# A change to a kernel

A Trainium2 kernel in raw Bass. Each change is traced through the code before it is run; then its result is given, and at the end why.

## The kernel

This version passes the check below. Parts that the changes do not touch are left out, as marked.

~~~python
from contextlib import ExitStack
import numpy as np
import concourse.bass as bass
from concourse import mybir
F32 = mybir.dt.float32
F32R = mybir.dt.float32r
BF16 = mybir.dt.bfloat16
I32 = mybir.dt.int32
ALU = mybir.AluOpType
ACT = mybir.ActivationFunctionType
AX_X = mybir.AxisListType.X
P = 128
# ... lines 13 to 21 left out
IDX_H, IDX_D, TOPK = 16, 128, 128
SCALE0 = float(NOPE + ROPE) ** -0.5
THETA = 10000.0
PROJ = Q_RANK + KV_RANK + ROPE + IDX_D + IDX_H
G0 = 4
NG0 = H0 // G0
# ... lines 28 to 30 left out
NKV, HD, REP = 8, 128, 4
# ... lines 32 to 44 left out
                0.7229568362236023, 1.0], np.float32)
NF4_BOUNDS = (NF4[:-1] + NF4[1:]) * np.float32(0.5)
# ... lines 47 to 53 stand in the diff
    pass
def passes(pe, out, pairs, start=True, stop=True):
# ... lines 56 to 63 left out
class Norm:
    def __init__(self, c, ctx, name):
        self.c = c
        nc = c.nc
        sem = lambda n: c.sem(f"{name}_{n}")
# ... lines 69 to 72 left out
        sb = lambda n, s, d=F32: ctx.enter_context(nc.sbuf_tensor(f"{name}_{n}", s, d))
# ... lines 74 to 76 left out
    def vector(self, dve, after=lambda t: None):
        c, nc = self.c, self.c.nc
        for t in range(TT):
            nc.vector.bn_stats(self.stats[:, t, :], c.X[:, t, :]).then_inc(self.stats_done, 1)
        for t in range(TT):
            dve.wait_ge(self.stats_done, t + 1)
            nc.vector.bn_aggr(self.mv[:, t, :], self.stats[:, t, :]).then_inc(self.stats_chain, 1)
        dve.wait_ge(self.stats_chain, TT)
        ve, std, r0, a, rstd = (self.tmp[:, i, :] for i in range(5))
        nc.vector.tensor_scalar(ve, self.mv[:, :, 1], EPS, None, ALU.add).then_inc(self.var_ready, 1)
        dve.wait_ge(self.std_ready, 1)
        newton(nc, dve, self.rstd_chain, ve, std, r0, a, rstd)
        for t in range(TT):
            if t >= 2:
                dve.wait_ge(self.z_turned, t - 1)
            nc.vector.tensor_scalar(self.z[:, t % 2, :], c.X[:, t, :], self.mv[:, t, 0:1], rstd[:, t:t + 1],
                                    ALU.subtract, ALU.mult).then_inc(self.z_ready, 1)
            if t:
                self.low(dve, t - 1)
                after(t - 1)
        self.low(dve, TT - 1)
        after(TT - 1)
# ... lines 99 to 131 left out
def setup(c):
    nc = c.nc
    with ExitStack() as ctx:
        sb = lambda n, s, d=F32: ctx.enter_context(nc.sbuf_tensor(n, s, d))
        w_raw, la, lb, lw = sb("w_raw", [P, KT, D]), sb("lora_a", [P, D]), sb("lora_b", [P, D]), sb("lora_w", [P, 1])
        loaded, ident_made, scaled, merged = c.sem("su_loaded"), c.sem("su_ident"), c.sem("su_scaled"), c.sem("su_mm")
        summed, kept = c.sem("su_summed"), c.sem("su_kept")
        x_loaded = c.sem("su_x")
        with nc.Block() as block:
            @block.sync
            def _(sp):
                sp.dma_start(la[:, :], c.ins["lora_a"]).then_inc(loaded, 16)
                sp.dma_start(lb[:, :], c.ins["lora_b"]).then_inc(loaded, 16)
                sp.dma_start(lw[:, :], c.ins["lora_w"].unsqueeze(1).broadcast_to([LORA_N, LORA_R]).unsqueeze(2)
                             ).then_inc(loaded, 16)
                sp.dma_start(w_raw[:, :, :], c.ins["w0"].rearrange("(k p) n -> p k n", p=P)).then_inc(loaded, 16)
                sp.dma_start(c.X[:, :, :], c.ins["x"].rearrange("(t p) n -> p t n", p=P)).then_inc(x_loaded, 16)
                sp.dma_start(c.nf_bias[:, :], c.ins["nf_bias"].partition_broadcast(P)).then_inc(x_loaded, 16)
# ... lines 150 to 163 left out
            def _(dve):
                dve.wait_ge(loaded, 64)
# ... lines 166 to 171 left out
            def _(pe):
                pe.wait_ge(scaled, 1)
                for k in range(KT):
# ... lines 175 to 228 stand in the diff
                                              self.acc[:, j, :], ALU.min, ALU.add).then_inc(self.stepped, 1)
# ... lines 230 to 240 stand in the diff
        dve.wait_ge(self.prepared, n(1, 3))
        nc.vector.tensor_scalar(self.safe[:, :], self.amax[:, b, :], 1e-37, None, ALU.max).then_inc(self.prepared, 1)
        dve.wait_ge(self.prepared, n(2, 3))
# ... lines 244 to 250 stand in the diff
        wide = self.amax[:, j, :].unsqueeze(2).broadcast_to([P, NF_W // QB, QB])
        acc = self.blocks(self.acc[:, j, :])
        dve.wait_ge(self.stepped, g.count(self.SLOTS, self.STEPS * (j + 1) + self.RING))
        nc.vector.tensor_tensor(acc, acc, wide, ALU.mult).then_inc(self.finished, 1)
def turn_weights(c):
    nc = c.nc
    with ExitStack() as ctx:
        sb = lambda n, s, d=F32: ctx.enter_context(nc.sbuf_tensor(n, s, d))
        rows, w3c, out = sb("tw_rows", [P, 2, D]), sb("tw_w3", [P, KT, P]), sb("tw_out", [P, 3, D])
        loaded, turned, copied, stored = c.sem("tw_loaded"), c.sem("tw_turned"), c.sem("tw_copied"), c.sem("tw_stored")
        with nc.Block() as block:
            @block.sync
            def _(sp):
                def load(i):
                    sp.wait_ge(turned, i + 1)
                    w12 = c.dq[:, NF_W:NF_W + NF_W3].rearrange("p (m n) -> p m n", m=2)
                    sp.dma_start(rows[:, :, :], w12[:, :, bass.ds(i * D, D)]).then_inc(loaded, 16)
                    for k in range(KT):
                        sp.dma_start(w3c[:, k, :], c.dq[:, bass.ds(i * P + (NF_W + NF_W3 + k * FH), P)]
                                     ).then_inc(loaded, 16)
                def keep(i):
                    sp.wait_ge(copied, i * 3 + 3)
                    sp.dma_start(c.wd[bass.ds(i, 1), :, :].rearrange("o p n -> (o p) n"),
                                 out[:, :, :].rearrange("p m n -> p (m n)")).then_inc(stored, 16)
                sp.sem_inc(stored, 16)
                load(0)
                with sp.Fori(0, FC - 1) as i:
                    load(i + 1)
                    keep(i)
                keep(FC - 1)
                sp.wait_ge(stored, 16 * FC + 16)
            @block.tensor
            def _(pe):
                pe.sem_inc(turned, 1)
                with pe.Fori(0, FC) as i:
                    pe.wait_ge(loaded, i * 80 + 80)
                    pe.wait_ge(stored, i * 16 + 16)
# ... lines 288 to 293 left out
            def _(act):
                with act.Fori(0, FC) as i:
                    act.wait_ge(turned, i + 2)
                    act.wait_ge(stored, i * 16 + 16)
# ... lines 298 to 300 left out
            def _(dve):
                with dve.Fori(0, FC) as i:
                    dve.wait_ge(turned, i + 2)
                    dve.wait_ge(stored, i * 16 + 16)
                    nc.vector.tensor_copy(out[:, 2, :].rearrange("p (t q e) -> p t e q", t=2, e=2),
                                          c.bank(2).rearrange("p (t e q) -> p t e q", t=2, e=2)).then_inc(copied, 1)
def ffn0(c, name, beside=None):
    nc = c.nc
    with ExitStack() as ctx:
        norm = Norm(c, ctx, name)
        product, biased, added = c.sem(f"{name}_product"), c.sem(f"{name}_biased"), c.sem(f"{name}_added")
        sb = lambda n, s, d=F32: ctx.enter_context(nc.sbuf_tensor(f"{name}_{n}", s, d))
# ... lines 313 to 315 left out
        job = beside(c, ctx) if beside else None
        with nc.Block() as block:
            @block.sync
            def _(sp):
                sp.dma_start(w[:, :, :], c.w0.rearrange("(k p) n -> p k n", p=P)).then_inc(w_loaded, 16)
                sp.dma_start(bias[:, :], c.ins["bias"].partition_broadcast(P)).then_inc(bias_loaded, 16)
# ... lines 322 to 369 left out
def ffn1(c, name):
    nc = c.nc
    HALF = T // 2
    with ExitStack() as ctx:
        norm = Norm(c, ctx, name)
        sb = lambda n, s, d=F32: ctx.enter_context(nc.sbuf_tensor(f"{name}_{n}", s, d))
# ... lines 376 to 379 left out
        sem = lambda n: c.sem(f"{name}_{n}")
# ... lines 381 to 389 left out
        def chunks(eng, f, half):
# ... lines 391 to 396 left out
        def ahead(first, eng, second, first_end=None, second_end=None):
# ... lines 398 to 407 left out
        with nc.Block() as block:
            @block.sync
            def _(sp):
                def load(n, par, half):
                    src = c.wd[bass.ds(n - half * FC, 1), :, :].rearrange("o p (m n) -> (o p) m n", m=3)
                    sp.wait_ge(in_lo, n + 1)
                    sp.dma_start(raw[:, par, 0:2, :], src[:, 0:2, :]).then_inc(in_loaded[par], 16)
                    sp.wait_ge(out_lo, n + 1)
                    sp.dma_start(raw[:, par, 2, :], src[:, 2, :]).then_inc(out_loaded[par], 16)
# ... lines 417 to 472 left out
            def _(act):
# ... lines 474 to 477 left out
                def in_high(n, par, nth):
                    act.wait_ge(in_loaded[par], nth * 16 + 16)
                    act.wait_ge(gated, n + 1)
                    nc.scalar.activation(wh[:, par, 0:2, :], raw[:, par, 0:2, :], ACT.Copy).then_inc(in_hi, 1)
                def out_high(n, par, nth):
                    act.wait_ge(out_loaded[par], nth * 16 + 16)
# ... lines 484 to 521 left out
def latents(c):
    nc = c.nc
    with ExitStack() as ctx:
        norm = Norm(c, ctx, "lt_norm")
        sb = lambda n, s, d=F32: ctx.enter_context(nc.sbuf_tensor(f"lt_{n}", s, d))
        sem = lambda n: c.sem(f"lt_{n}")
# ... lines 528 to 535 left out
        turned_part, u_ready, u_turned, u_hi, u_lo = sem("part"), sem("u"), sem("u_turned"), sem("u_hi"), sem("u_lo")
        v_base, v_hi, iw_done = sem("v"), sem("v_hi"), sem("iw")
        KV0, KP0, IK0, IW0 = Q_RANK, Q_RANK + KV_RANK, Q_RANK + KV_RANK + ROPE, PROJ - IDX_H
        with nc.Block() as block:
# ... lines 540 to 551 left out
            def _(sp):
                sp.dma_start(w[:, :, :], c.ins["proj"].rearrange("(k p) n -> p k n", p=P)).then_inc(w_loaded, 16)
                sp.dma_start(qw[:, :], c.ins["q_norm"].partition_broadcast(P)).then_inc(tables, 16)
                sp.dma_start(kw[:, :], c.ins["kv_norm"].partition_broadcast(P)).then_inc(tables, 16)
                sp.dma_start(cos[:, :, :], c.ins["key_cos"].rearrange("(h p) n -> p h n", p=P)).then_inc(tables, 16)
                sp.dma_start(sin[:, :, :], c.ins["key_sin"].rearrange("(h p) n -> p h n", p=P)).then_inc(tables, 16)
# ... lines 558 to 609 left out
            def _(dve):
# ... lines 611 to 623 left out
                nc.vector.tensor_scalar(c.IW[:, :, :], pj[:, :, IW0:PROJ], float(IDX_H) ** -0.5, float(IDX_D) ** -0.5,
# ... lines 625 to 663 left out
def indexer(c):
    nc = c.nc
    with ExitStack() as ctx:
        sb = lambda n, s, d=F32: ctx.enter_context(nc.sbuf_tensor(f"ix_{n}", s, d))
        sem = lambda n: c.sem(f"ix_{n}")
# ... lines 669 to 674 left out
        loaded = [sem("loaded0"), sem("loaded1")]
        w_hi, w_lo, q_done, q_hi, q_lo = ( sem("w_hi"), sem("w_lo"), sem("q"), sem("q_hi"),
                                                  sem("q_lo"))
# ... lines 678 to 688 stand in the diff
                def load(n, par, nth):
                    sp.wait_ge(w_lo, n + 1)
                    sp.dma_start(raw[:, par, :, :], c.ins["idx_wq"].rearrange("(k p) n -> p k n", p=P)
                                 [:, :, bass.ds(n * IDX_D, IDX_D)]).then_inc(loaded[par], 16)
                heads(sp, load)
            @block.gpsimd
            def _(pool):
# ... lines 696 to 700 left out
                def w_low(n, par, nth):
# ... lines 702 to 704 left out
                heads(pool, w_low)
                pool.wait_ge(summed, IDX_H * B + 2 * B)
# ... lines 707 to 709 left out
            def _(pe):
                pe.sem_inc(q_done, 2)
                def head(n, par):
                    pe.wait_ge(w_lo, n + 3)
                    pe.wait_ge(q_lo, n + 1)
                    pairs = []
                    for k in range(KT):
                        z = [x[:, k, :].rearrange("p (b s) -> p b s", b=B)[:, :, P:S] for x in (c.ZH, c.ZL)]
                        pairs += three(wh[:, par, k, :], wl[:, par, k, :], *z)
                    passes(pe, c.bank(par), pairs).then_inc(q_done, 1)
                def score_of(n, par):
                    pe.wait_ge(q_lo, n + 3)
                    pe.wait_ge(relued, n + 1)
                    for b in range(B):
                        q = [x[:, par, b * P:(b + 1) * P] for x in (qh, ql)]
                        k = [x[:, b * S:(b + 1) * S] for x in (c.IKH, c.IKL)]
# ... lines 726 to 732 stand in the diff
                def head(n, par, nth):
                    act.wait_ge(loaded[par], nth * 16 + 16)
                    act.wait_ge(q_done, n + 1)
                    nc.scalar.activation(wh[:, par, :, :], raw[:, par, :, :], ACT.Copy).then_inc(w_hi, 1)
                    act.wait_ge(q_done, n + 3)
                    act.wait_ge(scored, n + 1)
                    nc.scalar.activation(qh[:, par, :], c.bank(par), ACT.Copy).then_inc(q_hi, 1)
                    act.wait_ge(scored, n + 3)
# ... lines 741 to 747 stand in the diff
                dve.sem_inc(scored, 2)
                dve.sem_inc(summed, 2 * B)
                nc.vector.memset(score[:, :, :], 0.0).then_inc(found_zero := sem("score_zero"), 1)
                dve.wait_ge(found_zero, 1)
                def head(n, par, nth):
                    dve.wait_ge(q_hi, n + 1)
                    dve.wait_ge(scored, n + 1)
                    nc.vector.tensor_tensor(ql[:, par, :], c.bank(par), f32(qh[:, par, :]), ALU.subtract).then_inc(q_lo, 1)
                    dve.wait_ge(relued, n + 3)
                    for b in range(B):
                        dve.wait_ge(summed, n * B + (B + 1 + b))
# ... lines 759 to 765 stand in the diff
                dve.sem_inc(replaced, B)
                with dve.Fori(0, TOPK // 8) as r:
# ... lines 768 to 781 left out
def attention0(c):
# ... lines 783 to 785 left out
    NQ = 2 * G0
    HALF = T // 2
    with ExitStack() as ctx:
        sb = lambda n, s, d=F32: ctx.enter_context(nc.sbuf_tensor(f"a0_{n}", s, d))
        sem = lambda n: c.sem(f"a0_{n}")
# ... lines 791 to 813 left out
        tables, loaded, absorbed, values_in = sem("tables"), sem("loaded"), sem("absorbed"), sem("values")
# ... lines 815 to 820 left out
                                                      sem("o_lo"))
        projected, added, w_part = sem("projected"), sem("added"), sem("w_part")
# ... lines 823 to 831 stand in the diff
            def _(sp):
                sp.dma_start(cosq[pe_rows, :], c.ins["query_cos"]).then_inc(tables, 16)
                sp.dma_start(sinq[pe_rows, :], c.ins["query_sin"]).then_inc(tables, 16)
                with sp.Fori(0, NG0) as g:
# ... lines 836 to 838 left out
                    sp.dma_start(raw[:, :], c.ins["group0"][bass.ds(g, 1), :, :].rearrange("o p n -> (o p) n")
                                 ).then_inc(loaded, 16)
            @block.gpsimd
            def _(pool):
# ... lines 843 to 845 left out
                with pool.Fori(0, NG0) as g:
                    for k in range(NQ):
                        n, par = g * NQ + k, k % 2
# ... lines 849 to 860 left out
                    pool.wait_ge(q_full, g * NQ + (NQ + 2))
# ... lines 862 to 867 left out
            def _(pe):
# ... lines 869 to 874 left out
                def scores(g, u):
                    (b, pr) = place(u)
                    n = g * NU + u
                    if b == 0:
                        pe.wait_ge(q_lo, g * NQ + (2 + NQ // NPR * (pr + 1)))
                    if u < 2:
                        for read in (q_plain, q_cos, q_swap):
                            pe.wait_ge(read, g * NQ + NQ)
# ... lines 883 to 922 left out
                with pe.Fori(0, NG0) as g:
                    pe.wait_ge(loaded, g * 16 + 16)
# ... lines 925 to 936 left out
                    for k in range(NQ):
# ... lines 938 to 941 left out
                        if k >= 4:
                            pe.wait_ge(q_cos, g * NQ + (k - 3))
                            pe.wait_ge(q_swap, g * NQ + (k - 3))
                            pe.wait_ge(q_plain, g * NQ + (k - 3))
# ... lines 946 to 967 left out
            @block.scalar
            def _(act):
# ... lines 970 to 976 stand in the diff
                    act.wait_ge(q_prod, g * NQ + 1)
                    absw = PR.rearrange("p (h c n) -> p h c n", h=G0, c=2)
                    for part, src in ((slice(0, 64), absw), (slice(64, 128), qpe)):
                        nc.scalar.activation(w1h[:, :, part], src[:, :, 0, :], ACT.Copy).then_inc(w_hi, 1)
                        nc.scalar.activation(w2[0:64, :, part], src[0:64, :, 1, :], ACT.Copy).then_inc(w_hi, 1)
                        nc.scalar.activation(w2t[64:128, :, part], src[64:128, :, 1, :], ACT.Copy).then_inc(w_hi, 1)
# ... lines 983 to 986 left out
                    def q_high(k):
                        act.wait_ge(q_full, g * NQ + (k + 3))
                        act.wait_ge(q_plain, g * NQ + (k + 1))
# ... lines 990 to 994 left out
                    for k in range(NQ):
                        act.wait_ge(q_prod, g * NQ + (k + 2))
                        act.wait_ge(q_lo, g * NQ + (k + 1))
                        nc.scalar.activation(qf[0:64, k % 2, :], slot((k + 2) % 4)[0:64, :], ACT.Copy, scale=SCALE0
                                             ).then_inc(q_plain, 1)
# ... lines 1000 to 1006 stand in the diff
                        act.wait_ge(maxed, n + 1)
                        act.wait_ge(turned, n + 1)
# ... lines 1009 to 1027 left out
                    for u in range(NU):
# ... lines 1029 to 1037 left out
                        if u:
                            r_copy(u - 1)
# ... lines 1040 to 1053 stand in the diff
                dve.sem_inc(q_lo, 2)
                dve.sem_inc(w_part, 1)
                dve.sem_inc(recd, 2)
                dve.sem_inc(pt_lo, 1)
# ... lines 1058 to 1064 stand in the diff
                    dve.wait_ge(w_hi, g * 6 + 6)
                    for part, src in ((slice(0, 64), absw), (slice(64, 128), qpe)):
                        nc.vector.tensor_tensor(w1l[:, :, part], src[:, :, 0, :], f32(w1h[:, :, part]), ALU.subtract
                                                ).then_inc(raw_read, 1)
                        last = nc.vector.tensor_tensor(w2[64:128, :, part], src[64:128, :, 1, :],
                                                       f32(w2t[64:128, :, part]), ALU.subtract)
# ... lines 1071 to 1077 left out
                    def q_low(k):
                        h, half = k // 2, k % 2
                        toks = slice(half * HALF, (half + 1) * HALF)
                        dve.wait_ge(q_hi, g * NQ + (k + 1))
                        nc.vector.tensor_tensor(ql[:, h, toks], qf[:, k % 2, :], f32(qh[:, h, toks]), ALU.subtract
                                                ).then_inc(q_lo, 1)
                    for k in range(NQ):
                        n, par = g * NQ + k, k % 2
# ... lines 1086 to 1091 left out
                                                ).then_inc(q_cos, 1)
                        nc.vector.stream_shuffle(sw[pe_rows, par, :], bank[pe_rows, :], SWAP16).then_inc(q_swap, 1)
# ... lines 1094 to 1102 stand in the diff
                        dve.wait_ge(scored, n + 2)
                        dve.wait_ge(exped, n * 4 + 4)
# ... lines 1105 to 1113 left out
                    for u in range(NU):
# ... lines 1115 to 1126 left out
                        nc.vector.tensor_tensor(flat(p0l[:, s, :, :]), PT0, flat(f32(p0h[:, s, :, :])), ALU.subtract
                                                ).then_inc(pt_lo, 1)
# ... lines 1129 to 1147 stand in the diff
    def copy(sp):
        sp.dma_start(idx[:, :], c.ins["block_idx"].unsqueeze(0)).then_inc(listed, 16)
        sp.wait_ge(listed, 16)
        with sp.Fori(0, NSEL) as i:
            blk = sp.value_load(idx[0:1, bass.ds(i, 1)], min_val=0, max_val=NBLK - 1)
            for src, dst in ((c.ins["k_cache"], c.ks), (c.ins["v_cache"], c.vs)):
                sp.dma_start(dst[bass.ds(i * BLOCK, BLOCK), :],
                             src[bass.ds(blk, 1), :, :].rearrange("o r n -> (o r) n")).then_inc(copied, 16)
        sp.wait_ge(copied, 32 * NSEL)
    return copy
class Group:
    def __init__(self, i, off):
        self.i, self.off = i, off
    def count(self, per, more):
        const = self.off * per + more
        return const if self.i is None else self.i * per + const
    def later(self, n=1):
        return Group(self.i, self.off + n)
    def row(self):
        return self.count(1, 0)
    def is_(self, n):
        return self.i is None and self.off == n
def at_least(eng, sem, value):
    if not isinstance(value, int) or value > 0:
        eng.wait_ge(sem, value)
def attention1(c):
# ... lines 1174 to 1181 left out
    with ExitStack() as ctx:
        norm = Norm(c, ctx, "n1")
        sb = lambda n, s, d=F32: ctx.enter_context(nc.sbuf_tensor(f"a1_{n}", s, d))
        sem = lambda n: c.sem(f"a1_{n}")
# ... lines 1186 to 1227 left out
        for h in range(REP):
            for v in range(TT):
                for item in items_at(Group(None, 1), h, v):
# ... lines 1231 to 1234 left out
        def nth(g, item, h):
# ... lines 1236 to 1238 left out
        def query_item(g, h, half):
            if h == 0:
                if g.is_(0):
                    return FIRST_ITEMS - 2 + half
                return nth(g.later(-1), ("query", 0, half), 3)
            return nth(g, ("query", h, half), h - 1)
        def output_item(g, h, t):
            return nth(g, ("output", h // 2, t), h)
        def key_item(g, what):
            if g.is_(0):
                return [("keys", 0, 0), ("kv", 0, 0), ("kv", 0, 1), ("keys", 0, 1)].index(what)
            return nth(g.later(-1), what, 3)
# ... lines 1251 to 1258 left out
        tile = lambda g, h, v, more=0: g.count(NT, h * TT + v + more)
        unit = lambda g, h, v, more=0: g.count(NUN, h * NUH + v // 2 + more)
# ... lines 1261 to 1269 left out
        def walk(eng, step):
            for v in range(TT):
                step(Group(None, 0), 0, v)
            with eng.Fori(0, LAST) as i:
                for off, h in ((0, 1), (0, 2), (0, 3), (1, 0)):
                    for v in range(TT):
                        step(Group(i, off), h, v)
            for h in range(1, REP):
                for v in range(TT):
                    step(Group(None, LAST), h, v)
        with nc.Block() as block:
            @block.sync
            def _(sp):
                def load_w(g):
                    at_least(sp, w_lo, g.count(KT, 0))
                    sp.dma_start(raw[:, :, :], c.ins["group1"].rearrange("g (k p) n -> g p k n", p=P)
                                 [bass.ds(g.row(), 1), :, :, :].rearrange("o p k n -> (o p) k n")).then_inc(w_loaded, 16)
# ... lines 1287 to 1293 left out
                def load_wo(g, pair):
                    at_least(sp, wo_lo, g.count(2, pair))
                    sp.dma_start(raw_o[:, :, :], c.ins["wo1"].rearrange("(h p) n -> p h n", p=P)
                                 [:, bass.ds(g.count(REP, 2 * pair), 2), :]).then_inc(wo_loaded, 16)
# ... lines 1298 to 1304 left out
                sp.dma_start(fc[:, :], c.ins["cos1"].partition_broadcast(P)).then_inc(tables, 16)
                sp.dma_start(fs[:, :], c.ins["sin1"].partition_broadcast(P)).then_inc(tables, 16)
# ... lines 1307 to 1358 left out
            def _(pe):
# ... lines 1360 to 1424 left out
                def work(g, item, n):
                    kind, a, part = item
# ... lines 1427 to 1438 left out
                    else:
                        pair = g.count(2, a)
                        pe.wait_ge(wo_lo, pair)
                        pe.wait_ge(o_lo, g.count(NUN, 2 * NUH * a - NUH + part // 2 + 1))
# ... lines 1443 to 1487 left out
            def _(act):
# ... lines 1489 to 1512 left out
                def take(g, h, item, n):
                    kind, a, part = item
# ... lines 1515 to 1517 left out
                    if kind == "query":
                        head = g.count(REP, a)
# ... lines 1520 to 1540 left out
                def split_w(g, k):
                    act.wait_ge(rotated, g.count(2 * KT, 2 * k + 2))
                    if not g.is_(0):
                        act.wait_ge(work_done, through(query_item(g.later(-1), 3, 1)))
                    nc.scalar.activation(wh[:, k, :], raw[:, k, :], ACT.Copy).then_inc(w_hi, 1)
                def step(g, h, v):
# ... lines 1547 to 1563 left out
                    if early:
                        take(owner, h, early, nth(g, early, h))
                    if v % 2 and begun(g, h, v, 5):
                        o_high(*unit_before(g, h, v, 5))
                    if h == 2 and v >= 6 and not g.is_(LAST):
                        for k in range(2):
                            split_w(g.later(), 2 * (v - 6) + k)
# ... lines 1571 to 1575 left out
                zero_g = Group(None, 0)
# ... lines 1577 to 1579 left out
                for k in range(KT):
                    split_w(zero_g, k)
# ... lines 1582 to 1589 left out
                last_g = Group(None, LAST)
# ... lines 1591 to 1594 left out
            def _(dve):
                def max_of(g, h, v):
                    n, s = lambda more: tile(g, h, v, more), v % 2
                    dve.wait_ge(scored, n(1))
                    at_least(dve, exped, n(-1))
                    nc.vector.tensor_reduce(nmax[:, s:s + 1], c.psum[:, 2 * s:2 * s + 2, 0:HK],
                                            mybir.AxisListType.XY, ALU.max, negate=True).then_inc(maxed, 1)
                def recip(g, h, v):
                    dve.wait_ge(exped, tile(g, h, v, 1))
                    at_least(dve, turned, tile(g, h, v, -1))
                    nc.vector.reciprocal(rec[:, v % 4:v % 4 + 1], den[:, v % 2:v % 2 + 1]).then_inc(recd, 1)
                def low(g, h, v):
                    m, cols = (v // 2) % 2, slice((v % 2) * P, (v % 2 + 1) * P)
                    dve.wait_ge(pt_hi, tile(g, h, v, 1))
                    at_least(dve, r_copied, unit(g, h, v))
                    nc.vector.tensor_tensor(key_tiles(pl[:, m, :, cols]), turned_banks, f32(key_tiles(ph[:, m, :, cols])),
                                            ALU.subtract).then_inc(pt_lo, 1)
                def output(g, h, m):
                    n = lambda more: unit(g, h, 2 * m, more)
                    dve.wait_ge(pv_done, n(1))
                    dve.wait_ge(r_copied, n(1))
                    at_least(dve, o_lo, n(-1))
                    nc.vector.tensor_tensor(ot[:, m % 2, :], PO, rs[:, :], ALU.mult).then_inc(ot_done, 1)
                def take(g, item, n):
                    kind, a, part = item
                    if kind == "query":
                        toks = slice(part * HALF, (part + 1) * HALF)
                        dve.wait_ge(q_hi, g.count(2 * REP, 2 * a + part + 1))
                        nc.vector.scalar_tensor_tensor(ql[:, a % 2, toks], WORK, SCALE1, f32(qh[:, a % 2, toks]),
                                                       ALU.mult, ALU.subtract).then_inc(work_read, 1)
                    elif kind == "output":
                        add(part, WORK, n)
# ... lines 1627 to 1635 left out
                def step(g, h, v):
# ... lines 1637 to 1640 left out
                    if begun(g, h, v, 1) and (h, v) != (1, 0):
                        pg, phd, pv = (g, h, v - 1) if v else ((g, h - 1, TT - 1) if h else (g.later(-1), 3, TT - 1))
                        _, late = items_at(pg, phd, pv)
                        if late:
                            take(pg.later() if phd == 3 else pg, late, nth(pg, late, phd))
# ... lines 1646 to 1654 left out
                    if early:
                        take(owner, early, nth(g, early, h))
                    if (h, v) == (0, TT - 1) and late:
                        take(g, late, nth(g, late, h))
                zero_g = Group(None, 0)
# ... lines 1660 to 1666 left out
                last_g = Group(None, LAST)
# ... lines 1668 to 1672 left out
def store(c):
    nc = c.nc
    stored = c.sem("stored")
    with nc.Block() as block:
        @block.sync
        def _(sp):
            sp.dma_start(c.out.rearrange("(t p) n -> p t n", p=P), c.X[:, :, :]).then_inc(stored, 16)
            sp.wait_ge(stored, 16)
def macaron(nc, ins, out):
    c = Chip()
    c.nc, c.ins, c.out = nc, ins, out
    with ExitStack() as whole:
        c.sems = []
        c.sem = lambda n: c.sems.append(nc.alloc_semaphore(name=n)) or c.sems[-1]
        sb = lambda ctx, n, s, d=F32: ctx.enter_context(nc.sbuf_tensor(n, s, d))
# ... lines 1688 to 1692 left out
        c.dq = dram("dequantised", (P, (NF_PARTS + 1) * NF_W))
# ... lines 1694 to 1697 left out
        with ExitStack() as ctx:
            c.ident_bf, c.zero_bf = sb(ctx, "ident_bf", [P, P], BF16), sb(ctx, "zero_bf", [P, D], BF16)
            c.nf_bias = sb(ctx, "nf_bias", [P, len(NF4_STEPS)])
            setup(c)
            with ExitStack() as l0:
                c.UH, c.UL = sb(l0, "UH", [P, 3, T], F32R), sb(l0, "UL", [P, 3, T], F32R)
# ... lines 1704 to 1709 stand in the diff
                    ffn0(c, "f0", beside=gather)
                    latents(c)
# ... lines 1712 to 1715 left out
            with ExitStack() as l0:
                c.ZH, c.ZL = sb(l0, "ZH1", [P, KT, T], F32R), sb(l0, "ZL1", [P, KT, T], F32R)
# ... lines 1718 to 1727 left out
        store(c)
# ... lines 1729 to 1750 left out
def lay_out(a):
# ... lines 1752 to 1771 left out
    heads = lambda w: w.reshape(NG0, G0, P, -1).transpose(0, 2, 1, 3).reshape(NG0, P, -1)
    qn = heads(twice(qb[:, :, :NOPE]).transpose(1, 2, 0))
    kk = heads(kvb[:, :, :NOPE].transpose(1, 2, 0))
    kv = heads(kvb[:, :, NOPE:].transpose(1, 2, 0))
    ow = heads(np_("L0_attn_o_w").reshape(H0, VD, D))
    pe = twice(rope_order(qb[:, :, NOPE:])).reshape(2, P, NG0, G0, ROPE).transpose(2, 1, 3, 0, 4).reshape(NG0, P, -1)
# ... lines 1778 to 1787 left out
    out["nf"] = np.zeros((P, (NF_PARTS + 2) * NF_W), w3.dtype)
    for at, w in ((NF_W1, rows(np_("L1_ffn_w1"))), (NF_W2, rows(np_("L1_ffn_w2"))), (NF_W3, w3)):
        w = w.reshape(P, -1)
        out["nf"][:, at:at + w.shape[1]] = w
    return {n: np.ascontiguousarray(x) for n, x in out.items()}
def kernel(**inputs):
# ... lines 1794 to 1797 left out
    ins = {n[3:]: nc.dram_tensor(n, x.shape, mybir.dt.from_np(x.dtype), kind="ExternalInput").ap()
           for n, x in arrays.items()}
    out = nc.dram_tensor("out", (T, D), F32, kind="ExternalOutput").ap()
    macaron(nc, ins, out)
    r = _run(nc, [arrays], core_ids=[0])
    return r.results[0]["out"].reshape(B, S, D)
~~~

## The check

Each version is built for the chip and then run in the instruction-level simulator with its race detector on. The run must end, and the outputs must be finite and agree with the reference within bounds. A version can fail by a data race, a semaphore race, a deadlock, NaN or inf, wrong values, a read of memory that it has not written, or a refusal by the build. The simulator fills memory that was never written with NaN and refuses most reads of bytes that still belong to an earlier tile.

## Change 1, to the kernel above

~~~diff
--- before.py
+++ after.py
@@ -47,7 +47,8 @@
 NF4_STEPS = NF4[1:] - NF4[:-1]
 STEEP = 2.0 ** 60
 NF_W1, NF_W2, NF_W3 = 0, FC * D, 2 * FC * D
-NF_PARTS = 3 * NG0
+NF_BESIDE = IDX_H // 4
+NF_PARTS = 2 * (NF_BESIDE + NG0)
 NF_W = -(-(NF_W3 + 4 * FH) // (NF_PARTS * QB)) * QB
 SWAP16 = [(i + 16) % 32 for i in range(32)]
 class Chip:
@@ -175,54 +176,59 @@
                     pe.matmul(c.bank(k), la[:, k * P:(k + 1) * P], lb[:, :], start=True, stop=True).then_inc(merged, 1)
 class Dequant:
     STEPS = len(NF4_STEPS)
-    SLOTS = 3 * STEPS
+    SLOTS = 2 * STEPS
     RING = 5
     def __init__(self, c, ctx):
         self.c = c
         nc, nb = c.nc, NF_W // QB
         sb = lambda n, s: ctx.enter_context(nc.sbuf_tensor(f"dq_{n}", s, F32))
         sem = lambda n: c.sem(f"dq_{n}")
-        self.v, self.acc = sb("v", [P, 3, NF_W]), sb("acc", [P, 3, NF_W])
+        self.v, self.acc = sb("v", [P, 2, NF_W]), sb("acc", [P, 2, NF_W])
         self.rel = ctx.enter_context(nc.sbuf_tensor("dq_rel", [P, self.RING, NF_W], BF16))
-        self.amax, self.safe, self.inv = sb("amax", [P, 3, nb]), sb("safe", [P, nb]), sb("inv", [P, nb])
-        self.loaded, self.stored = [sem(f"loaded{j}") for j in range(3)], [sem(f"stored{j}") for j in range(3)]
+        self.amax, self.safe, self.inv = sb("amax", [P, 2, nb]), sb("safe", [P, nb]), sb("inv", [P, nb])
+        self.loaded, self.stored = [sem(f"loaded{j}") for j in range(2)], [sem(f"stored{j}") for j in range(2)]
         self.prepared, self.v_ready, self.acc_ready = sem("prepared"), sem("v_ready"), sem("acc_ready")
         self.rel_ready, self.stepped, self.finished = sem("rel_ready"), sem("stepped"), sem("finished")
     def load(self, act, g, j):
-        act.wait_ge(self.rel_ready, g.count(self.SLOTS, self.STEPS * max(j - 2, 0) + 1))
-        act.dma_start(self.v[:, j % 3, :], self.c.ins["nf"][:, bass.ds(g.count(3 * NF_W, j * NF_W), NF_W)]
-                      ).then_inc(self.loaded[j % 3], 16)
+        at_least(act, self.rel_ready, g.count(self.SLOTS, self.STEPS * (j - 1) + 1))
+        act.dma_start(self.v[:, j % 2, :], self.c.ins["nf"][:, bass.ds(g.count(2 * NF_W, j * NF_W), NF_W)]
+                      ).then_inc(self.loaded[j % 2], 16)
     def store(self, act, g, j):
-        act.wait_ge(self.finished, g.count(3, j + 4))
-        act.dma_start(self.c.dq[:, bass.ds(g.count(3 * NF_W, (j + 1) * NF_W), NF_W)], self.acc[:, j % 3, :]
-                      ).then_inc(self.stored[j % 3], 16)
+        act.wait_ge(self.finished, g.count(2, j + 3))
+        act.dma_start(self.c.dq[:, bass.ds(g.count(2 * NF_W, (j + 1) * NF_W), NF_W)], self.acc[:, j % 2, :]
+                      ).then_inc(self.stored[j % 2], 16)
     def scalar_begin(self, act):
         act.sem_inc(self.rel_ready, 1)
-        for j in range(2):
-            act.sem_inc(self.stored[j], 16)
-            self.load(act, Group(None, 0), j)
+        act.sem_inc(self.stored[0], 16)
+        self.load(act, Group(None, 0), 0)
+    def scalar_end(self, act):
+        groups = NF_BESIDE + NG0
+        self.store(act, Group(None, groups), -1)
+        act.wait_ge(self.stored[0], 16 * groups + 16)
+        act.wait_ge(self.stored[1], 16 * groups + 16)
+        act.wait_ge(self.loaded[0], 16 * groups + 16)
     def scalar(self, act, g, slot):
         if slot >= self.SLOTS:
             return
         j, s = divmod(slot, self.STEPS)
         if s == 0:
-            self.load(act, g, j + 2)
-            act.wait_ge(self.v_ready, g.count(3, j + 1))
-        if s == 8:
+            self.load(act, g, j + 1)
+            act.wait_ge(self.v_ready, g.count(2, j + 1))
+        if s == (3, 6)[j]:
             self.store(act, g, j - 1)
         act.wait_ge(self.stepped, g.count(self.SLOTS, slot + 1))
         self.c.nc.scalar.activation(self.rel[:, s % self.RING, :], self.v[:, j, :], ACT.Relu,
                                     bias=self.c.nf_bias[:, s:s + 1], scale=STEEP).then_inc(self.rel_ready, 1)
     def vector_begin(self, dve):
         dve.sem_inc(self.stepped, self.RING)
-        self.c.nc.vector.memset(self.acc[:, 2, :], 0.0).then_inc(self.finished, 3)
+        self.c.nc.vector.memset(self.acc[:, 1, :], 0.0).then_inc(self.finished, 2)
         self.prepare(dve, Group(None, 0), 0)
     def vector(self, dve, g, slot):
         if slot >= self.SLOTS:
             return
         j, s = divmod(slot, self.STEPS)
         if s == 0:
-            dve.wait_ge(self.acc_ready, g.count(3, j + 1))
+            dve.wait_ge(self.acc_ready, g.count(2, j + 1))
         dve.wait_ge(self.stepped, g.count(self.SLOTS, slot + self.RING))
         dve.wait_ge(self.rel_ready, g.count(self.SLOTS, slot + 2))
         self.c.nc.vector.scalar_tensor_tensor(self.acc[:, j, :], self.rel[:, s % self.RING, :], float(NF4_STEPS[s]),
@@ -230,11 +236,11 @@
     def blocks(self, ap):
         return ap.rearrange("p (b n) -> p b n", n=QB)
     def prepare(self, dve, g, j):
-        nc, b = self.c.nc, j % 3
-        n = lambda more, per=1: g.count(3 * per, j * per + more)
+        nc, b = self.c.nc, j % 2
+        n = lambda more, per=1: g.count(2 * per, j * per + more)
         wide = lambda ap: ap.unsqueeze(2).broadcast_to([P, NF_W // QB, QB])
         v = self.blocks(self.v[:, b, :])
-        dve.wait_ge(self.loaded[b], g.count(16, 16 * (j // 3 + 1)))
+        dve.wait_ge(self.loaded[b], g.count(16, 16 * (j // 2 + 1)))
         dve.wait_ge(self.finished, n(1))
         nc.vector.tensor_reduce(self.amax[:, b, :], v, AX_X, ALU.max, apply_absolute_value=True
                                 ).then_inc(self.prepared, 1)
@@ -244,7 +250,7 @@
         nc.vector.reciprocal(self.inv[:, :], self.safe[:, :]).then_inc(self.prepared, 1)
         dve.wait_ge(self.prepared, n(3, 3))
         nc.vector.tensor_tensor(v, v, wide(self.inv[:, :]), ALU.mult).then_inc(self.v_ready, 1)
-        dve.wait_ge(self.stored[b], g.count(16, 16 * (j // 3 + 1)))
+        dve.wait_ge(self.stored[b], g.count(16, 16 * (j // 2 + 1)))
         nc.vector.memset(self.acc[:, b, :], float(NF4[0])).then_inc(self.acc_ready, 1)
     def finish(self, dve, g, j):
         nc = self.c.nc
@@ -678,11 +684,16 @@
         scored, relued, summed = sem("scored"), sem("relu"), sem("summed")
         step = sem("step")
         base, masked, found, replaced, compared = sem("base"), sem("masked"), sem("found"), sem("replaced"), sem("same")
-        pairs_of_heads = IDX_H // 2
-        def heads(eng, f):
-            with eng.Fori(0, pairs_of_heads) as i:
-                for e in range(2):
-                    f(i * 2 + e, e, i)
+        def heads(eng, f, also=lambda g, e: None):
+            with eng.Fori(0, NF_BESIDE) as i:
+                for e in range(4):
+                    f(i * 4 + e, e % 2, i * 2 + e // 2)
+                    also(Group(i, 0), e)
+        def dequantise(part, eng):
+            def slots(g, e):
+                for slot_ in range(8 * e, 8 * e + 8):
+                    part(eng, g, slot_)
+            return slots
         with nc.Block() as block:
             @block.sync
             def _(sp):
@@ -726,7 +737,14 @@
                         out = c.bank(2 + 2 * par + b // 2)[:, (b % 2) * S:(b % 2 + 1) * S]
                         last = passes(pe, out, three(*q, *k))
                     last.then_inc(scored, 1)
-                heads(pe, lambda n, par, nth: (head(n, par), score_of(n, par)))
+                head(0, 0)
+                with pe.Fori(0, IDX_H // 2 - 1) as i:
+                    for e in range(2):
+                        head(i * 2 + (e + 1), 1 - e)
+                        score_of(i * 2 + e, e)
+                head(IDX_H - 1, 1)
+                score_of(IDX_H - 2, 0)
+                score_of(IDX_H - 1, 1)
             @block.scalar
             def _(act):
                 act.sem_inc(relued, 2)
@@ -741,7 +759,8 @@
                     act.wait_ge(summed, n * B + 1)
                     nc.scalar.activation(relu[:, par, :, :].rearrange("p b s -> p (b s)"),
                                          c.banks(2 + 2 * par, 2), ACT.Relu).then_inc(relued, 1)
-                heads(act, head)
+                c.dequant.scalar_begin(act)
+                heads(act, head, dequantise(c.dequant.scalar, act))
             @block.vector
             def _(dve):
                 dve.sem_inc(q_lo, 2)
@@ -759,7 +778,14 @@
                         nc.vector.scalar_tensor_tensor(score[:, b, :], relu[:, par, b, :],
                                                        c.IW[:, 2 * b + 1, bass.ds(n, 1)], score[:, b, :],
                                                        ALU.mult, ALU.add).then_inc(summed, 1)
-                heads(dve, head)
+                c.dequant.vector_begin(dve)
+                def also(g, e):
+                    dequantise(c.dequant.vector, dve)(g, e)
+                    if e in (0, 2):
+                        c.dequant.prepare(dve, g, 1 + e // 2)
+                    else:
+                        c.dequant.finish(dve, g, e // 2)
+                heads(dve, head, also)
                 dve.wait_ge(base, 1)
                 nc.vector.tensor_copy(score[:, :, :], work[:, :, :]).then_inc(base, 1)
                 dve.wait_ge(base, 2)
@@ -823,9 +849,9 @@
         slot = lambda k: c.bank(k)
         PT0, PT1, PO, PR = c.bank(4), c.bank(5), c.bank(6), c.bank(7)
         pe_rows = slice(64, 128)
-        beside = Dequant(c, ctx)
-        product_slots = lambda k: range(2 * k, 2 * k + 2)
-        unit_slots = lambda u: range(2 * NQ + 4 * u, 2 * NQ + 4 * u + 4)
+        beside = c.dequant
+        product_slots = lambda k: range(k, k + 1)
+        unit_slots = lambda u: range(NQ + 3 * u, NQ + 3 * u + 3)
         place = lambda u: (u % B, u // B)
         with nc.Block() as block:
             @block.sync
@@ -970,7 +996,6 @@
                 act.sem_inc(r_copied, 1)
                 act.sem_inc(exped, 8)
                 act.sem_inc(o_hi, 1)
-                beside.scalar_begin(act)
                 act.wait_ge(tables, 32)
                 with act.Fori(0, NG0) as g:
                     act.wait_ge(absorbed, g * 2 + 2)
@@ -1000,7 +1025,7 @@
                         if k:
                             q_high(k - 1)
                         for slot_ in product_slots(k):
-                            beside.scalar(act, Group(g, 0), slot_)
+                            beside.scalar(act, Group(g, NF_BESIDE), slot_)
                     q_high(NQ - 1)
                     def exps(u):
                         n, s = g * NU + u, u % 2
@@ -1040,14 +1065,11 @@
                         if u >= 2:
                             o_high(u - 2)
                         for slot_ in unit_slots(u):
-                            beside.scalar(act, Group(g, 0), slot_)
+                            beside.scalar(act, Group(g, NF_BESIDE), slot_)
                     r_copy(NU - 1)
                     o_high(NU - 2)
                     o_high(NU - 1)
-                beside.store(act, Group(None, NG0), -1)
-                for j in range(3):
-                    act.wait_ge(beside.stored[j], 16 * NG0 + 16)
-                    act.wait_ge(beside.loaded[j], 16 * NG0 + (16 if j < 2 else 0))
+                beside.scalar_end(act)
             @block.vector
             def _(dve):
                 dve.sem_inc(raw_read, 1)
@@ -1058,7 +1080,6 @@
                 dve.sem_inc(ot_done, 1)
                 dve.sem_inc(added, 1)
                 dve.sem_inc(scored, 1)
-                beside.vector_begin(dve)
                 dve.wait_ge(tables, 32)
                 with dve.Fori(0, NG0) as g:
                     absw = PR.rearrange("p (h c n) -> p h c n", h=G0, c=2)
@@ -1094,9 +1115,7 @@
                         if k:
                             q_low(k - 1)
                             for slot_ in product_slots(k - 1):
-                                beside.vector(dve, Group(g, 0), slot_)
-                        if k == 4:
-                            beside.prepare(dve, Group(g, 0), 1)
+                                beside.vector(dve, Group(g, NF_BESIDE), slot_)
                     q_low(NQ - 1)
                     def maxes(u):
                         n, s = g * NU + u, u % 2
@@ -1129,19 +1148,19 @@
                         if u >= 2:
                             outputs(u - 2)
                         for slot_ in unit_slots(u - 1) if u else product_slots(NQ - 1):
-                            beside.vector(dve, Group(g, 0), slot_)
-                        if u in (0, 4):
-                            beside.finish(dve, Group(g, 0), u // 4)
-                        if u in (2, 5):
-                            beside.prepare(dve, Group(g, 0), 2 + u // 5)
+                            beside.vector(dve, Group(g, NF_BESIDE), slot_)
+                        if u == 3:
+                            beside.finish(dve, Group(g, NF_BESIDE), 0)
+                        if u in (0, 6):
+                            beside.prepare(dve, Group(g, NF_BESIDE), 1 + u // 6)
                     outputs(NU - 2)
                     outputs(NU - 1)
                     for t in range(TT):
                         dve.wait_ge(projected, g * TT + (t + 2))
                         nc.vector.tensor_tensor(c.X[:, t, :], slot(t % 4), c.X[:, t, :], ALU.add).then_inc(added, 1)
                     for slot_ in unit_slots(NU - 1):
-                        beside.vector(dve, Group(g, 0), slot_)
-                    beside.finish(dve, Group(g, 0), 2)
+                        beside.vector(dve, Group(g, NF_BESIDE), slot_)
+                    beside.finish(dve, Group(g, NF_BESIDE), 1)
 def gather(c, ctx):
     idx = ctx.enter_context(c.nc.sbuf_tensor("ga_idx", [1, NSEL], I32))
     listed, copied = c.sem("ga_listed"), c.sem("ga_copied")
@@ -1704,6 +1723,7 @@
                 c.V = sb(l0, "V", [P, TT, 192])
                 c.VH, c.VL = sb(l0, "VH", [P, TT, 192], F32R), sb(l0, "VL", [P, TT, 192], F32R)
                 c.IW, c.mask = sb(l0, "IW", [P, TT, IDX_H]), sb(l0, "mask", [P, B, 2, S], BF16)
+                c.dequant = Dequant(c, l0)
                 with ExitStack() as z:
                     c.ZH, c.ZL = sb(z, "ZH0", [P, KT, T], F32R), sb(z, "ZL0", [P, KT, T], F32R)
                     c.IKH, c.IKL = sb(z, "IKH", [P, T], F32R), sb(z, "IKL", [P, T], F32R)
~~~

### Trace

1. Hunks in order.
 - Constants: `NF_BESIDE = IDX_H // 4` = 4, and `NF_PARTS = 2 * (NF_BESIDE + NG0)`.
 - `Dequant`: three buffers `v`, `acc`, `amax` become two; `loaded` and `stored` become pairs; `load`, `store` and the begin/end counts change; `scalar_end` is new.
 - `prepare` and its modulus: 3 becomes 2.
 - `indexer.heads`: loop of 4 trips, four heads each, with a hook `also`; `dequantise` emits 8 slots per head.
 - Indexer tensor queue: `head` and `score_of` are skewed by one head (banks 0-1 and 2-5, semaphores `w_lo`, `q_lo`, `q_done`, `relued`, `scored`).
 - Indexer scalar and vector queues: dequantising is added after each head.
 - `attention0`: uses `c.dequant`, fewer slots, `Group(g, NF_BESIDE)`; its begin calls are removed.
 - `macaron`: `c.dequant` is allocated in `l0`.

2. Constants. NF4 has 16 values, so `NF4_STEPS` has 15, `STEPS` = 15, `SLOTS` = 30. The indexer emits 4 × 8 = 32 slots per group, with the surplus cut by `if slot >= self.SLOTS: return`. In attention0, `NQ` = 8; products give slots 0-7 and units give 8 + 3u. `NU` is on a line left out; the old 16 + 4u with 45 slots suggests 8, which gives 8 to 31. That covers 30.

3. Do the two-buffer counts close? `finished` starts at 2 by the memset.
 - `store(g, -1)` waits 2g + 2; at g = 0 the memset satisfies it and `acc[1]` is written zeros.
 - `finish(g, 0)` raises it to 2g + 3, which `store(g, 0)` (`j + 3`) and `prepare(g, 2)` (`n(1)` with j = 2) both wait for. `finish(g, 1)` gives 2g + 4, the next group's 2(g+1) + 2.
 - `stored[1]` after `store(g, -1)` is 16g + 16, as `prepare(g, 1)` asks. `stored[0]` begins at 16 and `store(g, 0)` makes it 16g + 32, as `prepare(g, 2)` asks.

4. Do loads overwrite a live `v`? `load(g, 1)` waits `rel_ready` at 30g + 1, so every earlier group's activation has read `v[1]`. `load(g, 2)` is issued at slot 15 and waits 30g + 16, so slots 0-14 have read `v[0]`. The first `load` has the count -14, which `at_least` skips; nothing has used `v[0]` then. `amax[0]` is last read by `finish(g, 0)`, before `prepare(g, 2)` passes `finished`. These accesses are ordered.

5. Dequant ends. The last `load` reads part 2(NF_BESIDE + NG0) = `NF_PARTS`, inside the `NF_PARTS + 2` parts of `out["nf"]`. The final `store` writes part `NF_PARTS` of the `NF_PARTS + 1` in `c.dq`. `scalar_end` asks 16·groups + 16 of `stored[0]`, `stored[1]` and `loaded[0]`; each collects exactly that.

6. Placement in the indexer's vector queue. e = 0: slots 0-7, then `prepare(g, 1)`; e = 1: slots 8-15, where slot 15 has its `acc_ready` of 2g + 2, then `finish(g, 0)`, whose `stepped` of 30g + 20 follows slot 14. e = 2: slots 16-23, then `prepare(g, 2)`; the scalar queue stores at slot 21, in the same head. e = 3: the remainder and `finish(g, 1)`. In attention0 slot 15 falls at u = 3, after `prepare` at u = 0, and `finish` 0 follows at u = 3. The arithmetic agrees.

7. Space. The class now lives through ffn0, latents and indexer. Its widths depend on constants left out, so no total can be formed.

8. Indexer tensor queue, indices. `head(0, 0)`; i = 0: `head(1, 1)`, `score_of(0, 0)`, `head(2, 0)`, `score_of(1, 1)`; middle i = 3: heads 7, 8 and scores 6, 7; last i = 6: heads 13, 14 and scores 12, 13. The tail has `head(15, 1)`, scores 14 and 15. All 16 appear once with the right parity.

9. Can the tensor queue reach `score_of(0, 0)`? It first issues `head(1, 1)`, which waits `pe.wait_ge(w_lo, n + 3)`, that is `w_lo` >= 4. The start value of `w_lo` stands on lines left out, but `sp.wait_ge(w_lo, n + 1)` guards a two-slot `raw`: load 2 reuses slot 0 at `w_lo` >= 3, which must mean `w_low(0)` is done. So the start is 2 and 4 means `w_low(1)` is done.

10. What does `w_low(1)` need? It produces the remainder of the weights of head 1, hence the rounded `wh[:, 1, :, :]`, written only by `nc.scalar.activation(wh[:, par, :, :], raw[:, par, :, :], ACT.Copy).then_inc(w_hi, 1)` inside the scalar `head(1)`. Its wait line is left out, but without a wait on `w_hi` the passing version would read `wh` unordered.

11. When does the scalar queue reach `head(1)`? It runs `head(0)` whole: it writes `wh`, passes `act.wait_ge(q_done, n + 3)` = 3 after tensor head 0 (start 2), passes `scored` >= 1, writes `qh`, and then meets `act.wait_ge(scored, n + 3)` = 3. `dve.sem_inc(scored, 2)` gives 2; the third comes only from `last.then_inc(scored, 1)` in `score_of(0, 0)`. The diff leaves that order in the scalar `head` untouched and only appends the hook after it.

12. Could anything break the ring? Tensor: `head(1)` before `score_of(0)`, waiting for `w_lo` = 4. Pool: `w_low(1)` waiting for `w_hi` = 2. Scalar: `head(1)` behind `scored` >= 3. Tensor again: `score_of(0)`. The Trainium skill's overview gives each engine its own instruction stream, meeting others only through semaphores, and the PSUM page calls the ScalarE queue strict FIFO, so a blocked wait is not passed by the later copy. The old tensor order, head n then score n, released `scored` before head n + 1; the skew removes that.

13. Other waits in the skew. `q_lo` for `head(1)` needs 2, which the start meets; `score_of(0)` needs `q_lo` >= 3 from the vector engine after `qh`, which is reachable. Only `w_lo` closes the ring.

14. Weighing. The two-buffer dequantiser's counts close, and space remains open. The skewed tensor order makes a cycle at the first head pair on every schedule: tensor, pool and scalar stand still with `scored` = 2 and `w_hi` = 1. The forecast is a hang in the indexer.

Verdict before the run: it deadlocks (chance of passing: 5 in 100).

### Result

The version deadlocked.

~~~text
DeadlockException: Deadlock detected!
simulate(): machine quiescent with 6 timeline(s) still parked — deadlock:
  Core 0: PE waits for PL, PL waits for ACT, ACT waits for PE.
  The program has branches, so an instruction said to be still to come may never run.
  Core 0: PE is stuck at I-1104 (RegisterAlu, just before kernel.py:59): ix_w_lo (Sem167) is 3 and must be >= 4. PL I-1057 (TensorTensor, kernel.py:714) adds 1 on each pass of its loop, and PL is stuck in that loop at I-1061; 3 more instructions would add to it.
  Core 0: PL is stuck at I-1061 (TensorTensor, kernel.py:714): ix_w_hi (Sem166) is 1 and must be >= 2. ACT I-1233 (Activation, kernel.py:754) adds 1 on each pass of its loop, and ACT is stuck in that loop at I-10296; 3 more instructions would add to it.
  Core 0: ACT is stuck at I-10296 (FusedRegOps, just before kernel.py:760): ix_scored (Sem171) is 2 and must be >= 3. PE I-1135 (Matmult, kernel.py:59) would add 1, but comes 26 instructions after I-1104, where PE is stuck; 3 more instructions would add to it.
  Core 0: SP is stuck at I-10291 (FusedRegOps, just before kernel.py:702): ix_w_lo (Sem167) is 3 and must be >= 4. PL I-1057 (TensorTensor, kernel.py:714) adds 1 on each pass of its loop, and PL is stuck in that loop at I-1061; 3 more instructions would add to it.
  Core 0: DVE is stuck at I-10305 (FusedRegOps, just before kernel.py:778): ix_relu (Sem172) is 2 and must be >= 3. ACT I-1245 (Activation, kernel.py:760) would add 1, but comes 1 instruction after I-10296, where ACT is stuck; 3 more instructions would add to it.
~~~

## Trying a fix

Steps 9 to 12 found it: PE has `ix_w_lo` 3 and needs 4 for `head(1, 1)`, PL has `ix_w_hi` 1 and needs 2, ACT has `ix_scored` 2 and needs 3. ACT must round the next head's weights before its relu; that keeps the skew.

~~~diff
--- before.py
+++ after.py
@@ -749,8 +749,9 @@
             def _(act):
                 act.sem_inc(relued, 2)
-                def head(n, par, nth):
+                def weights(n, par, nth):
                     act.wait_ge(loaded[par], nth * 16 + 16)
                     act.wait_ge(q_done, n + 1)
                     nc.scalar.activation(wh[:, par, :, :], raw[:, par, :, :], ACT.Copy).then_inc(w_hi, 1)
+                def head(n, par):
                     act.wait_ge(q_done, n + 3)
                     act.wait_ge(scored, n + 1)
@@ -761,5 +762,15 @@
                                          c.banks(2 + 2 * par, 2), ACT.Relu).then_inc(relued, 1)
                 c.dequant.scalar_begin(act)
-                heads(act, head, dequantise(c.dequant.scalar, act))
+                slots = dequantise(c.dequant.scalar, act)
+                def four(g):
+                    for e in range(4):
+                        if e < 3 or g.i is not None:
+                            weights(g.count(4, e + 1), (e + 1) % 2, g.count(2, (e + 1) // 2))
+                        head(g.count(4, e), e % 2)
+                        slots(g, e)
+                weights(0, 0, 0)
+                with act.Fori(0, NF_BESIDE - 1) as i:
+                    four(Group(i, 0))
+                four(Group(None, NF_BESIDE - 1))
             @block.vector
             def _(dve):
~~~

ACT now writes `wh` for head n + 1 before it waits for score n, and its wait `q_done` >= n + 2 needs only head n - 1, so the ring opens. The last trip stands outside the loop, so 16 weight copies meet 16 loads. No buffer or semaphore is added. What remains is the dequantiser, which the deadlock hid: its SBUF lifetime already built, its counts close, but its races and waits across blocks never ran. Chance of passing: 77 in 100.

The patched version passed the check.

The run confirms that the ring is open and that the two-buffer dequantiser passes; it was not run on a chip. The patch cures the fault and keeps the skew. It changes one order: `qh` of head n now queues behind the wait for the load, and the weight copy, of head n + 1. "ACT must round the next head's weights before its relu" names one cure, not the only one: the old tensor order would also open the ring, without the skew.

## Why change 1 failed

Each queue stops at its own unmet wait, so a step that one queue advances needs its producers, direct or further back, free of any wait that only the delayed step releases. The rule comes from the code and the message. Before the change, score n was issued ahead of head n + 1, which protected the scalar order. A chip would hang as well: the Trainium skill's hang page gives an unsatisfiable set of semaphore waits as a cause; not run there.

The trace in hindsight. The forecast was right, by the real cause. Steps 9 to 12 decided it. The starting `w_lo` of 2 and the pool's wait on `w_hi` rested on left-out lines; the message settles both. `NU` = 8 in step 2 was inferred from the old slot count and stays unprinted. Step 7 left space open; the build got as far as a run, and the patched version passed, so space is settled. That version keeps the two-buffer dequantiser unchanged, so the counts of steps 3 to 6 held in the simulator.

To carry over. When one engine's loop is skewed by a step, check for each wait of the advanced step whether its producer, or a producer further back in the chain, sits on another in-order queue behind a wait that only the delayed step releases. Here the direct producer was the pool queue, and the blocked one behind it was the scalar queue.
